# A change to a kernel

A Trainium2 kernel in raw Bass. Each change is traced through the code before it is run; then its result is given, and at the end why.

## The inputs

From the reference program:

~~~python
kernel_name = 'mk_early_fusion_d1_tok_img768_r4_19c204'
~~~

The reference program's inputs, by name, type and shape:

~~~text
x: float32 [16, 3, 96, 96]
txt: float32 [16, 77, 192]
L0_tok_proj_w: float32 [192, 768]
L0_tok_proj_b: float32 [192]
L0_attn_w_qkv: float32 [192, 576]
L0_attn_b_qkv: float32 [576]
L0_attn_scale: float32 [12]
L0_attn_w_proj: float32 [192, 192]
L0_attn_b_proj: float32 [192]
L0_ffn_posembed: float32 [16, 192]
L0_ffn_pos_w: float32 [192, 192]
L0_ffn_pos_b: float32 [192]
L0_ffn_gate_w: float32 [192, 192]
L0_ffn_gate_b: float32 [192]
L0_ffn_eg_w: float32 [16, 96, 192]
L0_ffn_eu_w: float32 [16, 96, 192]
L0_ffn_ed_w: float32 [16, 192, 192]
L0_ffn_sg_w: float32 [192, 384]
L0_ffn_su_w: float32 [192, 384]
L0_ffn_sd_w: float32 [384, 192]
L0_ffn_ln_g: float32 [192]
L0_ffn_ln_b: float32 [192]
L0_ffn_m1_w: float32 [192, 192]
L0_ffn_m1_b: float32 [192]
L0_ffn_m2_w: float32 [192, 192]
L0_ffn_m2_b: float32 [192]
~~~

## The kernel

This version passes the check below. Parts that the changes do not touch are left out, as marked.

~~~python
from contextlib import ExitStack
import concourse.bass as bass
from concourse import mybir
F32 = mybir.dt.float32
BF16 = mybir.dt.bfloat16
U16 = mybir.dt.uint16
ALU = mybir.AluOpType
ACT = mybir.ActivationFunctionType
AX_X = mybir.AxisListType.X
IMAGES, CHANNELS, SIDE, PATCH = 16, 3, 96, 16
PATCHES = (SIDE // PATCH) ** 2
TEXT = 77
TOK = PATCHES + TEXT
# ... lines 14 to 24 left out
GRP = 4
BPT = EXPERTS // GRP
COLS = GRP * TOP
TILE = 128
OCT = 16
PER = TILE // OCT
LO, HI = 16, D // 16
TILES = TOKENS // TILE
REST = TOKENS - TILES * TILE
PACK = TILE // REST
BANDS = EXPERTS // PACK
assert REST == OCT and PACK == PER
LOW_P = 32
CODE_K = 2 * PER + 1
# ... lines 39 to 45 left out
TABLE = 16 * PER * 2
LAST = BPT * TILES
AFTER = OCT * (LAST + 1)
# ... lines 49 to 61 left out
def attention_steps():
    at, used = {}, set()
    for i in range(2, IMAGES):
        step = max(at.get((i - 1, "turn_o"), -1) + 1, PERIOD * (i - 2))
        for stage in STAGES:
# ... lines 67 to 70 left out
            at[i, stage] = step
            used.add(step)
    return at
# ... lines 74 to 81 left out
PE_STAGE = {step: pair for pair, step in ATT_PE.items()}
OUT_STAGE = {step + 1: pair for pair, step in ATT_PE.items()}
MORE_STAGE = {}
for _pair, _step in ATT_MORE.items():
    MORE_STAGE.setdefault(_step, []).append(_pair)
def max_after():
    spots = {}
    for i in range(2, IMAGES):
        rounds = 2 * ROUNDS * (ATT_PE[i, "s2"] + 5 - 8) // OCT + 2 * (2 * ROUNDS)
        block, r = divmod(rounds, 2 * ROUNDS)
        spots[block, r // ROUNDS, r % ROUNDS] = i
    return spots
MAX_AFTER = max_after()
def stored_before(n):
    return [i for i in range(2, IMAGES) if -(-(ATT_PE[i, "turn_h"] + 1 - 15) // OCT) + 1 == n]
def bank_of(i, stage):
    k = NTH[i, stage] - 1
    return FIRST_BANKS[k % len(FIRST_BANKS)] if k < len(FIRST) else MISC_B
def octet(o):
    return OCT // QUADS * (o % QUADS) + o // QUADS
REST_LIST = [(0, "band", 1), (1, None, 0), (2, None, 1), (3, "band", 0)]
assert len(REST_LIST) == REST_UNITS
def units_of(m):
    first = [(0, None, 0), (1, None, 1)] if m == 0 else []
    return first + [(2 + GRP * m + j, GRP * m + j, None) for j in range(GRP)]
UNIT_SPOTS = {0: [5, 8, 11, 14], 1: [1, 3, 5, 8, 11, 14], 2: [5, 9, 13, 15], 3: [5, 9, 13, 15]}
TAIL_SPOTS = [5, 7, 9, 11]
GATE_SPOTS = {0: {1: (3, 0), 3: (3, 1)}, 1: {}, 2: {3: (0, 0), 7: (0, 1), 11: (1, 0)}, 3: {3: (1, 1), 7: (2, 0), 11: (2, 1)}}
# ... lines 110 to 119 stand in the diff
    at = {}
    for n in range(1, LAST + 2):
        t, g = tile_of(n)
        tm, units = (t if g else t - 1), units_of((g - 1) % BPT)
        if tm == 0:
            units = REST_LIST
        for (u, e, half), spot in zip(units, TAIL_SPOTS if n > LAST else UNIT_SPOTS[g]):
            at[OCT * n + spot] = (tm, u, e, half)
    return at
def gate_steps():
    at = {OCT * 0 + o: (1,) + pair for o, pair in REST_GATES.items()}
    for n in range(1, LAST + 1):
        t, g = tile_of(n)
        for o, (b, pair) in GATE_SPOTS[g].items():
            if g == 0 or t < TILES:
                at[OCT * n + o] = (t if g == 0 else t + 1, b, pair)
    return at
# ... lines 137 to 142 stand in the diff
LAST_BANKS = [GU_B, CODE_B, CODE_B + 1, LOOK_B[0]]
FINAL_PE_AT, FINAL_ACT_AT, FINAL_POOL_AT = final_steps(FINAL_PE), final_steps(FINAL_ACT), final_steps(FINAL_POOL)
EARLY_GATES = [(0, 0, 0), (1, 0, 0), (1, 0, 1), (1, 1, 0), (1, 1, 1)]
GU_USES = [("gate",) + use for use in EARLY_GATES]
GU_USES += [use for step, use in sorted([(s, ("gate",) + x) for s, x in GATE_AT.items()] +
                                        [(s, ("unit", x[0], x[1])) for s, x in UNIT_AT.items()])]
GU_NTH = {use: k + 1 for k, use in enumerate(GU_USES)}
MISC_USES = [("stage",) + pair for pair in FIRST]
MISC_USES += [use for step, use in sorted([(s, ("stage",) + x) for s, x in PE_STAGE.items()] +
                                          [(s, ("turn", n)) for s, n in TURN_AT.items()] +
                                          [(s, ("final",) + x) for s, x in FINAL_PE_AT.items()])]
MISC_NTH = {use: k + 1 for k, use in enumerate(MISC_USES)}
assert len(GU_NTH) == len(GU_USES) and len(MISC_NTH) == len(MISC_USES)
assert not set(UNIT_AT) & set(GATE_AT)
assert not set(TURN_AT) & set(PE_STAGE) and not set(FINAL_PE_AT) & set(PE_STAGE) and not set(FINAL_PE_AT) & set(TURN_AT)
def slots(slot):
    slot(0, 0)
    for t in range(1, TILES + 1):
        for g in range(BPT):
            slot(t, g)
def units_before(t):
    return 0 if t == 0 else REST_UNITS + UNITS * (t - 1)
def pairs_before(t, g):
    return 0 if t == 0 else BANDS // 2 + 2 * (BPT * (t - 1) + g)
def experts_of(n):
    return BANDS if n == 0 else GRP
# ... lines 169 to 174 left out
def build(nc, patches, txt, w_patch, b_patch, w_qk, scale, w_v, w_o, pos_t, w_pos, w_gate, b_gate, w_shared,
# ... lines 176 to 180 left out
    digit_d = nc.dram_tensor("digit_d", [2, 2, 2, TILE, COLS], BF16, kind="Internal").ap()
    with ExitStack() as ctx:
        def sb(name, shape, dt=F32):
            return ctx.enter_context(nc.sbuf_tensor(name, shape, dt))
        def sem(name):
            return ctx.enter_context(nc.semaphore(name))
# ... lines 187 to 190 left out
        wexp = sb("wexp", [TOP, 2, GRP, 2 * D])
        wdown = sb("wdown", [HALF, 2, GRP, 2, D])
        gatew = sb("gatew", [HALF + 1, 2, D])
        pe_col = sb("pe_col", [HALF, 2, EXPERTS])
        rows = sb("rows", [128, OCT, COLS], BF16)
# ... lines 196 to 199 left out
        place = sb("place", [128, PER // 2, 32])
# ... lines 201 to 229 left out
        keys = sb("keys", [TILE, BPT, GRP, D])
        keys_rest = keys[:, BPT - 1, 0:BANDS]
        vals = sb("vals", [TILE, 2, GRP, TOP])
        idx = sb("idx", [TILE, 2, GRP, TOP], U16)
        digits = sb("digits", [TILE, 2, COLS], U16)
        dcode = sb("dcode", [TILE, 2, 2, COLS], BF16)
        codew = sb("codew", [128, 128], BF16)
        code = sb("code", [TILE, 4, 2, COLS])
        ntop = sb("ntop", [TILE, 2, GRP])
        esum = sb("esum", [TILE, 2, GRP])
        einv = sb("einv", [TILE, 2, GRP])
        ew = sb("ew", [TILE, 2, GRP, TOP])
        looked_s = sb("looked_s", [TILE, 4, COLS])
        picked = sb("picked", [TILE, PICKS, COLS])
        xs = sb("xs", [TILE, GRP, TOP])
        xw = sb("xw", [TILE, GRP, TOP])
        xwt = sb("xwt", [TOP, GRP, TILE])
# ... lines 247 to 264 left out
        w_pos_s = early[0:HALF + 1, 512:512 + 2 * D].rearrange("p (k d) -> p k d", k=2)
        pos_s = early[0:HALF + 1, 896:896 + 2 * EXPERTS].rearrange("p (k e) -> p k e", k=2)
        scl = early[:, 928:928 + HEADS]
        pe_row = early[0:EXPERTS, 960:960 + D]
        pstat = early[0:EXPERTS, 1152:1156]
        codef = early[:, 1156:1156 + 128]
        placef = early[:, 1284:1284 + 144]
        spare = picked[:].rearrange("p a c -> p (a c)")
        nt_packed = spare[0:HALF + 1, 0:2 * BANDS * TILE].rearrange("p (k b e j) -> p k b e j", k=2, b=BANDS, e=PACK)
        embed_in, qk_in, v_in, mask_in_s, o_in, pe_in, consts_in = (sem("embed_in"), sem("qk_in"), sem("v_in"), sem("mask_in_s"),
                                                                    sem("o_in"), sem("pe_in"), sem("consts_in"))
        late_in, powers_in = sem("late_in"), sem("powers_in")
        weights_in = sem("even_weights_in"), sem("odd_weights_in")
        patch_in = sem("even_patch_in"), sem("odd_patch_in")
        text_in = sem("even_text_in"), sem("odd_text_in")
        zeroed, scaled_q, pe_max, pe_norm, gates_set = (sem("zeroed"), sem("scaled_q"), sem("pe_max"), sem("pe_norm"), sem("gates_set"))
        pe_mm, pe_exp, pe_col_ready, masked, placed_w = sem("pe_mm"), sem("pe_exp"), sem("pe_col_ready"), sem("masked"), sem("placed_w")
        att_done, misc_out, gu_out = sem("att_done"), sem("misc_out"), sem("gu_out")
        att_mean, att_square, att_var, att_rstd, att_norm = (sem("att_mean"), sem("att_square"), sem("att_var"), sem("att_rstd"),
                                                             sem("att_norm"))
        att_max, att_exp, att_rinv, att_o = sem("att_max"), sem("att_exp"), sem("att_rinv"), sem("att_o")
        tok_out, norm_out, normt_out = sem("tok_out"), sem("norm_out"), sem("normt_out")
        nt_gate_in, nt_mlp_in, resid_in, nt_rest_in, rest_out = (sem("nt_gate_in"), sem("nt_mlp_in"), sem("resid_in"),
                                                                 sem("nt_rest_in"), sem("rest_out"))
        packed, gated = sem("packed"), sem("gated")
        chains = sem("chain_first"), sem("chain_second")
        plain, ranked, coded, digits_out, rows_in = sem("plain"), sem("ranked"), sem("coded"), sem("digits_out"), sem("rows_in")
        inverted, weights_ready = sem("inverted"), sem("weights_ready")
        code_done, code_ready = sem("code_done"), sem("code_ready")
        table_in = sem("table_first_in"), sem("table_second_in")
        looked, looked_out, picked_ready, placed = sem("looked"), sem("looked_out"), sem("picked_ready"), sem("placed")
        scaled, weighted, x_turned = sem("scaled"), sem("weighted"), sem("x_turned")
        gate_up, half_hidden = sem("gate_up"), sem("half_hidden")
        hidden, downed = sem("hidden"), sem("downed")
        y_out, mean_ready, squared, var_ready, rstd_ready = (sem("y_out"), sem("mean_ready"), sem("squared"), sem("var_ready"),
                                                             sem("rstd_ready"))
        shift_ready, yn_ready, y_turned = sem("shift_ready"), sem("yn_ready"), sem("y_turned")
        tanh_ready, half_st1 = sem("tanh_ready"), sem("half_st1")
        m1_done, st1_ready, m2_done, fin_ready = sem("m1_done"), sem("st1_ready"), sem("m2_done"), sem("fin_ready")
        out_done, out_last = sem("out_done"), sem("out_last")
        code_low, picked_last, doubled = sem("code_low"), sem("picked_last"), sem("doubled")
        ZEROED, QK_IN, PE_IN, CONSTS, LATE = 14, 32, 64, 16, 16 * 10
        def code_base(n, a):
            return 64 * (n % 2) + LOW_P * a
        def turn_view(i, stage):
            return ps[0:HALF, bank_of(i, stage), 0:256].rearrange("p (k j) -> p k j", k=2)[:, :, 0:TOK]
        def expert_load(t, m):
            return 1 + 2 * (t - 1) + m // 2
        def stage_out(i, stage):
            return MISC_NTH["stage", i, stage]
        def keys_of(t, g, pair):
            return GU_NTH["gate", t, g, pair]
        with nc.Block() as block:
            @block.sync
            def _(sp):
# ... lines 320 to 324 left out
                def store_image(i):
                    at = slice(i * TOK, (i + 1) * TOK)
                    sp.wait_ge(att_norm, LN[i, "proj"])
                    sp.dma_start(tok_d[at, :], h2[:]).then_inc(tok_out, 16)
                    sp.dma_start(norm_d[at, :], hs[:]).then_inc(norm_out, 16)
# ... lines 330 to 336 left out
                    sp.dma_start(normt_d[:, :, at], hst[:]).then_inc(normt_out, 16)
# ... lines 338 to 343 left out
                    sp.wait_ge(tok_out, 16 * last_image(t) + 16)
                    many = REST if t == 0 else TILE
                    sp.dma_start(resid[0:many, :], tok_d[start(t):start(t) + many, :]).then_inc(resid_in, 16)
                def load_experts(first, par, used=0):
                    if used:
                        sp.wait_ge(gate_up, used)
                    sp.dma_start(wexp[:, par], w_exp[:, first:first + GRP, :]).then_inc(weights_in[par], 16)
                    if used:
                        sp.wait_ge(downed, used)
                    sp.dma_start(wdown[:, par], w_down[:, first:first + GRP, :, :]).then_inc(weights_in[par], 16)
                def build_table(t, part):
                    if t:
                        sp.wait_ge(norm_out, 16 * last_image(t) + 16)
                        sp.wait_ge(looked, OCT * block_no(t, 0) - OCT // 2 * (1 - part))
                        src = norm_d[start(t):start(t) + TILE, :]
                    else:
                        sp.wait_ge(rest_out, 16)
                        src = rest_d
                    src = src.rearrange("(q r j) (hi lo) -> r j hi q lo", q=QUADS, j=PER, lo=LO)
                    for r in range(2 * part, 2 * part + 2):
                        for j in range(PER):
                            sp.dma_start(table[HI * j:HI * (j + 1), QUADS * r:QUADS * (r + 1), LO * j:LO * (j + 1)],
                                         src[r, j]).then_inc(table_in[part], 16)
                def slot(t, g):
# ... lines 368 to 387 stand in the diff
                            load_image(i + 2)
                    if g == 2 and t < TILES:
                        sp.wait_ge(gated, pairs_before(t + 1, 0))
                        load_gate(t + 1)
                        sp.wait_ge(gate_up, units_before(t) + 2)
                        load_mlp(t + 1)
                    if (t, g) == (1, 0):
                        load_experts(0, 0, 1)
                        load_experts(GRP, 1, 1)
                    elif t and (t, g) != (1, 1):
                        load_experts(GRP * g, g % 2, units_before(t if g >= 2 else t - 1) + 2 + GRP * ((g + 2) % 4 + 1))
                    if g == 3:
                        sp.wait_ge(fin_ready, t)
                        load_resid(t)
                        if t < TILES:
                            build_table(t + 1, 0)
                sp.dma_start(patch[:, 0], patches[0]).then_inc(patch_in[0], 16)
                sp.dma_start(wpatch[:], w_patch).then_inc(embed_in, 16)
                sp.dma_start(text[PATCHES:TOK, 0, :], txt[0]).then_inc(text_in[0], 16)
                sp.dma_start(bpatch[:], b_patch).then_inc(embed_in, 16)
                sp.dma_start(wv[:], w_v).then_inc(v_in, 16)
                sp.dma_start(wo[:], w_o).then_inc(o_in, 16)
                load_image(1)
                sp.dma_start(codef[0:32], code_in[0:32, 0, :]).then_inc(late_in, 16)
# ... lines 412 to 430 left out
                build_table(0, 0)
                build_table(0, 1)
                load_experts(2 * GRP, 0)
                load_experts(3 * GRP, 1)
# ... lines 435 to 441 left out
            def _(dve):
# ... lines 443 to 451 left out
                nc.vector.tensor_tensor(
                    wqk[:, :, 0:HG, :].rearrange("p k c (h d) -> p k (c h) d", h=4),
                    wqk[:, :, 0:HG, :].rearrange("p k c (h d) -> p k (c h) d", h=4),
                    bass.AP(tensor=scl.tensor, offset=scl.offset,
                            ap=[list(scl.ap[0]), [0, 2], [1, HEADS], [0, 32]]), ALU.mult).then_inc(scaled_q, 1)
                dve.wait_ge(pe_mm, 1)
                nc.vector.tensor_reduce(pstat[:, 0:1], ps[0:EXPERTS, MISC_B, 0:D], AX_X, ALU.max, negate=True).then_inc(pe_max, 1)
                nc.vector.memset(rows[:], 1.0).then_inc(zeroed, 1)
# ... lines 460 to 462 left out
                nc.vector.tensor_scalar(pe_row, pe_row, pstat[:, 2:3], None, ALU.mult).then_inc(pe_norm, 1)
# ... lines 464 to 467 left out
                nc.vector.memset(ps[:, Y_B, 0:D], 0.0).then_inc(zeroed, 1)
                dve.wait_ge(pe_in, PE_IN)
                dve.wait_ge(pe_col_ready, 1)
                for e in range(EXPERTS):
                    for part in range(2):
                        nc.vector.tensor_scalar(wgate[0:HALF, part, e, :], gatew[0:HALF, part, :], pe_col[:, part, e:e + 1],
                                                None, ALU.mult).then_inc(gates_set, 1)
                def score_max(i):
                    for c in range(HG):
                        dve.wait_ge(misc_out, stage_out(i, f"s{c}"))
                        nc.vector.tensor_reduce(nmax[:, 4 * c:4 * c + 4], score[:, c], AX_X, ALU.max, negate=True).then_inc(att_max, 1)
                for i in range(2):
                    score_max(i)
                LAST_STEP = 2 * (2 * ROUNDS - 1) + 1
                def close_pair(pair):
                    dve.wait_ge(chains[pair], LAST_STEP)
                    dve.sem_clear(chains[pair])
                def close_block(n):
                    many, par = experts_of(n), n % 2
                    last = 1 if many > 2 else 0
                    dve.wait_ge(chains[last], LAST_STEP)
                    nc.vector.tensor_scalar(ntop[:, par, 0:many], vals[:, par, 0:many, 0], -1.0, None, ALU.mult)
                    if n:
                        dve.wait_ge(plain, n)
# ... lines 492 to 497 stand in the diff
                    many, par = experts_of(n), n % 2
                    from_keys = keys_rest if t == 0 else keys[:, g]
                    for pair in range(many // 2):
                        chain = chains[pair]
                        dve.wait_ge(gu_out, keys_of(t, g, pair))
                        if pair == 0 and n >= 2:
                            dve.wait_ge(weights_ready, n - 1)
                        done = 0
                        two = [2 * pair, 2 * pair + 1]
                        for r in range(ROUNDS):
                            at = slice(8 * r, 8 * r + 8)
                            for x, e in enumerate(two):
                                if r:
                                    dve.wait_ge(chain, done - 1 + x)
                                nc.vector.max(vals[:, par, e, at], from_keys[:, e, :]).then_inc(chain, 1)
                            done += 2
                            for x, e in enumerate(two):
                                dve.wait_ge(chain, done - 1 + x)
                                found = nc.vector.max_index(idx[:, par, e, at], vals[:, par, e, at], from_keys[:, e, :])
                                if r < ROUNDS - 1:
                                    nc.vector.match_replace(from_keys[:, e, :], vals[:, par, e, at], from_keys[:, e, :],
                                                            NEG).then_inc(chain, 1)
                            if r < ROUNDS - 1:
                                done += 2
# ... lines 522 to 530 left out
                    if n == LAST or t == 0:
                        close_block(n)
                slots(slot)
                def low_codes(o):
                    dve.wait_ge(code_done, OCT * LAST + o + 1)
                    if o < 4:
                        dve.wait_ge(picked_ready, OCT * LAST + o - 3)
                    nc.vector.tensor_scalar(code[:, o % 4, 1, :], ps[:, CODE_B + 1, 0:COLS], 0.0, None, ALU.max).then_inc(code_low, 1)
                def pick(o):
                    dve.wait_ge(looked, OCT * LAST + o + 1)
                    if o % QUADS == 0:
                        dve.wait_ge(placed, QUADS * LAST + (o - PICKS) // QUADS + 1)
                    dve.wait_ge(code_low, o + 1)
                    nc.vector.tensor_tensor(picked[:, o % PICKS, :], ps[:, LOOK_B[o % 2], 0:COLS], code[:, o % 4, 1, :],
                                            ALU.mult).then_inc(picked_last, 1)
                def hide_last(j):
# ... lines 547 to 552 left out
                    for c in range(2):
                        ins = nc.vector.scalar_tensor_tensor(place_of[:, c], tanh_of[:, c], 1.0, gu[:, 0, c], ALU.add, ALU.mult)
                    ins.then_inc(doubled, 1)
                    dve.wait_ge(doubled, j + 1)
                    nc.vector.tensor_tensor(place_of, place_of, gu[:, 1], ALU.mult).then_inc(hidden, 1)
# ... lines 558 to 562 left out
                dve.wait_ge(placed, QUADS * LAST + QUADS)
                dve.wait_ge(inverted, LAST + 1)
                dve.wait_ge(x_turned, LAST)
                for e in range(GRP):
                    ins = nc.vector.scalar_tensor_tensor(xw[:, e, :], ps[:, XG_B, e * TOP:(e + 1) * TOP], einv[:, LAST % 2, e:e + 1],
                                                         ew[:, LAST % 2, e, :], ALU.mult, ALU.mult)
# ... lines 569 to 572 left out
                nc.vector.scalar_tensor_tensor(st1[0:HALF], zt[:], 1.0, st1[0:HALF], ALU.add, ALU.mult).then_inc(st1_ready, 1)
# ... lines 574 to 576 left out
                nc.vector.scalar_tensor_tensor(fin[:], ps[:, MISC_B, 0:D], 0.5, resid[:], ALU.mult, ALU.add).then_inc(fin_ready, 1)
            @block.scalar
            def _(act):
                def attend_out(i, stage):
# ... lines 581 to 590 left out
                    if stage == "k":
                        for j in range(4):
                            at = slice(32 * j, 32 * j + 32)
                            ins = nc.scalar.activation(kz[at, :, j, :], ps[at, bank, 0:HG * TOK].rearrange("p (c j) -> p c j", c=HG),
# ... lines 595 to 644 left out
                def turned_out(n):
                    many = experts_of(n)
# ... lines 647 to 649 left out
                def prepare(n):
                    act.wait_ge(ranked, n + 1)
                    if n:
                        act.wait_ge(digits_out, 16 * n)
                    w = experts_of(n) * TOP
                    nc.scalar.activation(dcode[:, :, 1, 0:w], digits[:, :, 0:w], ACT.Copy).then_inc(plain, 1)
                def exponentials(n, e):
                    par = n % 2
                    if e == 0 and n >= 2:
                        act.wait_ge(weighted, n - 1)
                    ins = nc.scalar.activation(ew[:, par, e, :], vals[:, par, e, :], ACT.Exp, bias=ntop[:, par, e:e + 1],
                                               accum_out=esum[:, par, e:e + 1])
                    if e == experts_of(n) - 1:
                        ins.then_inc(weights_ready, 1)
                def code_out(n, o):
                    act.wait_ge(code_done, OCT * n + o + 1)
                    if n == LAST:
                        act.wait_ge(looked, OCT * n + o - 3)
                    elif n or o >= 4:
                        act.wait_ge(picked_ready, OCT * n + o - 3)
                    w = experts_of(n) * TOP
                    if n < LAST:
                        nc.scalar.activation(code[:, o % 4, :, 0:w], ps[:, CODE_B:CODE_B + 2, 0:w], ACT.Relu).then_inc(code_ready, 1)
                    else:
                        nc.scalar.activation(code[:, o % 4, 0, :], ps[:, CODE_B, 0:COLS], ACT.Relu).then_inc(code_ready, 1)
                def looked_up(n, o):
                    w = experts_of(n) * TOP
                    act.wait_ge(looked, OCT * n + o + 1)
                    if n or o >= 4:
                        act.wait_ge(picked_ready, OCT * n + o - 3)
                    nc.scalar.activation(looked_s[:, o % 4, 0:w], ps[:, LOOK_B[o % 2], 0:w], ACT.Copy).then_inc(looked_out, 1)
                def step_work(step):
                    n, o = divmod(step, OCT)
                    if step - 1 in UNIT_AT:
                        activate(*UNIT_AT[step - 1][0:3])
                    if step - 1 in GATE_AT:
                        keys_out(*GATE_AT[step - 1])
                    if 0 < n <= LAST + 1 and o == 1:
                        scale_out(n - 1)
                    if step - 1 in TURN_AT:
                        turned_out(TURN_AT[step - 1])
                    if step in OUT_STAGE:
# ... lines 692 to 701 stand in the diff
                    n = block_no(t, g)
                    for o in range(OCT):
                        if n < LAST:
                            looked_up(n, o)
                        if o + 2 < OCT:
                            code_out(n, o + 2)
                        elif n < LAST:
                            code_out(n + 1, o + 2 - OCT)
                        step_work(OCT * n + o)
                def activate(tm, u, e):
                    width = REST if tm == 0 and e is None else TILE
                    act.wait_ge(gate_up, units_before(tm) + u + 1)
                    if u >= 2 or tm:
                        act.wait_ge(hidden, units_before(tm) + u - 1)
                    gu = ps[0:HALF, GU_B, :].rearrange("p (a c j) -> p a c j", a=2, c=2)
                    if width == TILE:
                        nc.scalar.activation(tanh_s[:, u % 2], gu[:, 0], ACT.Tanh, scale=0.5)
                        nc.scalar.activation(gu_s[:, u % 2], gu, ACT.Copy).then_inc(gu_out, 1)
                    else:
                        nc.scalar.activation(tanh_s[:, u % 2, :, 0:width], gu[:, 0, :, 0:width], ACT.Tanh, scale=0.5)
                        for a in range(2):
                            ins = nc.scalar.activation(gu_s[:, u % 2, a, :, 0:width], gu[:, a, :, 0:width], ACT.Copy)
                        ins.then_inc(gu_out, 1)
                def scale_out(n):
# ... lines 726 to 729 left out
                    for e in range(experts_of(n)):
# ... lines 731 to 738 left out
                def final(t, what):
                    if what == "y":
                        y_taken(t)
                    if what == "square":
# ... lines 743 to 795 left out
                for r in range(PER // 2):
                    nc.scalar.activation(place[:, r, PER * r:PER * r + PER],
                                         placef[:, OCT - 1:OCT - 1 + 128].rearrange("p (j o) -> p j o", o=OCT)[:, :, 0],
                                         ACT.Copy).then_inc(placed_w, 1)
                prepare(0)
                for e in range(BANDS):
                    exponentials(0, e)
# ... lines 803 to 809 left out
                turned_out(LAST)
# ... lines 811 to 815 left out
                for what in ("y", "square", "norm", "zt", "st1"):
                    final(TILES, what)
            @block.gpsimd
            def _(pool):
                def attend(i, stage):
                    if stage in ("embed", "proj"):
                        k = 0 if stage == "embed" else 1
                        pool.wait_ge(misc_out, stage_out(i, stage))
                        nc.gpsimd.tensor_scalar(stat[:, k, 1:2], stat[:, k, 0:1], -1.0 / D, 0.0, ALU.mult, ALU.add).then_inc(att_mean, 1)
                    if stage == "mix":
# ... lines 826 to 831 left out
                        nc.gpsimd.tensor_tensor(o_s[:].rearrange("p (h d) -> p h d", h=HEADS), mix[:, :, 0:DH],
                                                bass.AP(tensor=rinv[:].tensor, offset=rinv[:].offset,
                                                        ap=[list(rinv[:].ap[0]), [1, HEADS], [0, DH]]), ALU.mult).then_inc(att_o, 1)
                def attend_more(i, stage):
                    if stage in ("embed", "proj"):
# ... lines 837 to 839 left out
                        nc.gpsimd.tensor_scalar(stat[:, k, 2:3], stat[:, k, 2:3], 1.0 / D, EPS1, ALU.mult, ALU.add).then_inc(att_var, 1)
# ... lines 841 to 843 left out
                        nc.gpsimd.tensor_scalar((hs if k else xn)[:], h2[:] if k else h[:, i % 2, :], stat[:, k, 1:2], stat[:, k, 3:4],
                                                ALU.add, ALU.mult).then_inc(att_norm, 1)
                def hide(tm, u, e):
# ... lines 847 to 851 left out
                    w = slice(0, width)
                    nc.gpsimd.tensor_tensor(prod_s[:, u % 2, :, w], gu_s[:, u % 2, 0, :, w], gu_s[:, u % 2, 1, :, w],
                                            ALU.mult).then_inc(half_hidden, 1)
                    pool.wait_ge(half_hidden, 2 * before + 1)
                    nc.gpsimd.tensor_tensor(turned_s[:, u % 2, :, w], prod_s[:, u % 2, :, w], tanh_s[:, u % 2, :, w],
                                            ALU.mult).then_inc(half_hidden, 1)
# ... lines 858 to 860 left out
                def pack():
                    pool.wait_ge(misc_out, stage_out(0, "turn_h"))
                    pool.wait_ge(pe_col_ready, 1)
                    for k in range(2):
                        t_ap, p_ap = hst[:, k, 0:REST], pe_col[:, k, :]
                        nc.gpsimd.tensor_tensor(
                            nt_packed[0:HALF, k].rearrange("p b e j -> p (b e) j"),
                            bass.AP(tensor=t_ap.tensor, offset=t_ap.offset, ap=[list(t_ap.ap[0]), [0, EXPERTS], [1, REST]]),
                            bass.AP(tensor=p_ap.tensor, offset=p_ap.offset, ap=[list(p_ap.ap[0]), [1, EXPERTS], [0, REST]]),
                            ALU.mult).then_inc(packed, 1)
                def square(n):
                    pool.wait_ge(plain, n + 1)
                    w = slice(0, experts_of(n) * TOP)
                    nc.gpsimd.tensor_tensor(dcode[:, :, 0, w], dcode[:, :, 1, w], dcode[:, :, 1, w], ALU.mult).then_inc(coded, 1)
                def weigh(n):
                    par, e = n % 2, slice(0, experts_of(n))
                    pool.wait_ge(scaled, n + 1)
                    if n:
                        pool.wait_ge(x_turned, n)
                    nc.gpsimd.tensor_tensor(xw[:, e], xs[:, e], ew[:, par, e], ALU.mult).then_inc(weighted, 1)
                def invert(n):
                    par, many = n % 2, experts_of(n)
                    pool.wait_ge(weights_ready, n + 1)
                    nc.gpsimd.tensor_tensor(einv[:, par, 0:many], esum[:, par, 0:many], powers[:, 4:4 + many], ALU.pow).then_inc(inverted, 1)
                def step_work(step):
                    n, o = divmod(step, OCT)
                    if 0 < n <= LAST + 1 and o == 1:
# ... lines 888 to 895 stand in the diff
                        attend(*OUT_STAGE[step])
                    for pair in MORE_STAGE.get(step, ()):
                        attend_more(*pair)
                    if step in FINAL_POOL_AT:
                        final(*FINAL_POOL_AT[step])
                def slot(t, g):
                    n = block_no(t, g)
                    w = slice(0, experts_of(n) * TOP)
                    for o in range(OCT):
                        if n == LAST:
                            step_work(OCT * n + o)
                            continue
                        pool.wait_ge(looked_out, OCT * n + o + 1)
                        if (n or o >= PICKS) and o % QUADS == 0:
                            pool.wait_ge(placed, QUADS * n + (o - PICKS) // QUADS + 1)
                        nc.gpsimd.tensor_tensor(picked[:, o % PICKS, w], looked_s[:, o % 4, w], code[:, o % 4, 1, w],
                                                ALU.mult).then_inc(picked_ready, 1)
                        step_work(OCT * n + o)
                def final(t, step):
                    if step == 0:
                        pool.wait_ge(y_out, t + 1)
                        nc.gpsimd.tensor_scalar(st[:, 1:2], st[:, 0:1], -1.0 / D, 0.0, ALU.mult, ALU.add).then_inc(mean_ready, 1)
                    if step == 1:
                        pool.wait_ge(squared, t + 1)
                        nc.gpsimd.tensor_scalar(st[:, 3:4], st[:, 2:3], 1.0 / D, EPS2, ALU.mult, ALU.add).then_inc(var_ready, 1)
# ... lines 921 to 923 left out
                        nc.gpsimd.tensor_tensor(st[:, 5:6], st[:, 1:2], st[:, 4:5], ALU.mult).then_inc(shift_ready, 1)
                    if step == 2:
                        pool.wait_ge(tanh_ready, t + 1)
                        nc.gpsimd.tensor_tensor(zt[:], zt[:], st1[0:HALF], ALU.mult).then_inc(half_st1, 1)
# ... lines 928 to 948 left out
                square(0)
# ... lines 950 to 954 left out
            def _(pe):
                def attend(i, stage):
# ... lines 957 to 961 left out
                    elif k > len(FIRST_BANKS):
# ... lines 963 to 1017 left out
                            ins = nc.tensor.matmul(ps[0:TOK, bank, hd * (DH + 1):(hd + 1) * (DH + 1)], probt[:, hd, :], v[:, hd, :],
                                                   start=True, stop=True)
                        ins.then_inc(att_done, 1)
                    if stage == "proj":
                        pe.wait_ge(misc_out, stage_out(i, "turn_o"))
                        if i == 0:
                            pe.wait_ge(o_in, 16)
                        for x in range(2):
                            nc.tensor.matmul(whole, ot[:, x, :], wo[:, x, :], start=(x == 0), stop=False)
                        nc.tensor.matmul(whole, ident[0:TOK, 0:TOK], h[:, par, :], start=False, stop=True).then_inc(att_done, 1)
                def gate(t, g, pair):
                    bank = MISC_B if (t, g, pair) in EARLY_GATES else GU_B
                    pe.wait_ge(gu_out, keys_of(t, g, pair) - 1)
                    if (g, pair) == (0, 0):
                        pe.wait_ge(nt_gate_in, 16 * t)
                    for k in range(2):
                        ins = nc.tensor.matmul(ps[:, bank, 0:2 * D], nt_gate[0:HALF + k, k, :],
                                               wgate[0:HALF + k, k, GRP * g + 2 * pair:GRP * g + 2 * pair + 2, :],
                                               start=(k == 0), stop=(k == 1))
                    ins.then_inc(gated, 1)
                def gate_rest():
                    pe.wait_ge(packed, 2)
                    for band in range(BANDS):
                        for k in range(2):
                            ins = nc.tensor.matmul(ps[:, MISC_B, band * D:(band + 1) * D], nt_packed[0:HALF + k, k, band],
# ... lines 1043 to 1049 stand in the diff
                    if n == LAST and o:
                        pe.wait_ge(code_low, o)
                    w = slice(0, experts_of(n) * TOP)
                    for a in range(2):
                        at = slice(code_base(n, a), code_base(n, a) + CODE_K)
                        ins = nc.tensor.matmul(ps[:, CODE_B + a, w], codew[at, :], rows[at, octet(o), w], start=True, stop=True)
                    ins.then_inc(code_done, 1)
                def look(n, o):
                    w = slice(0, experts_of(n) * TOP)
                    if tile_of(n)[1] == 0 and o in (0, OCT // 2):
                        pe.wait_ge(table_in[1 if o else 0], TABLE * tile_of(n)[0] + TABLE)
                    pe.wait_ge(code_ready, OCT * n + o + 1)
                    if n == LAST and o >= 2:
                        pe.wait_ge(picked_last, o - 1)
                    elif n or o >= 2:
                        pe.wait_ge(looked_out, OCT * n + o - 1)
                    ins = nc.tensor.matmul(ps[:, LOOK_B[o % 2], w], table[:, o, :], code[:, o % 4, 0, w], start=True, stop=True)
                    ins.then_inc(looked, 1)
                def put(n, r):
                    if r == 0 and n:
                        pe.wait_ge(scaled, n)
                    if n == LAST:
                        pe.wait_ge(picked_last, QUADS * (r + 1))
                    else:
                        pe.wait_ge(picked_ready, OCT * n + QUADS * (r + 1))
                    w = slice(0, experts_of(n) * TOP)
# ... lines 1076 to 1080 left out
                def turn_x(n):
                    pe.wait_ge(misc_out, MISC_NTH["turn", n] - 1)
                    pe.wait_ge(weighted, n + 1)
                    for e in range(experts_of(n)):
                        ins = nc.tensor.transpose(ps[0:TOP, MISC_B, e * TILE:(e + 1) * TILE], xw[:, e, :], ident[:])
                    ins.then_inc(x_turned, 1)
                def up(tm, u, e, half, bank=GU_B):
# ... lines 1088 to 1098 left out
                    elif e is not None and (e % GRP == 0):
                        pe.wait_ge(misc_out, MISC_NTH["turn", block_no(tm, e // GRP)])
                        pe.wait_ge(weights_in[e // GRP % 2], 32 * expert_load(tm, e // GRP) + 32)
                    if bank == GU_B:
                        pe.wait_ge(gu_out, GU_NTH["unit", tm, u] - 1)
                    for a in range(2):
                        for c in range(2):
                            wide = REST if rest_tile and e is None else TILE
                            at = a * D + c * HALF
# ... lines 1108 to 1112 left out
                            elif e == "band":
                                for x in range(PACK):
                                    own = slice(x * REST, (x + 1) * REST)
                                    ins = nc.tensor.matmul(dst[:, own], wexp[:, x // GRP, x % GRP, at:at + HALF], xwt[:, half, own],
                                                           start=True, stop=True)
                            else:
                                ins = nc.tensor.matmul(dst, wexp[:, e // GRP % 2, e % GRP, at:at + HALF], xwt[:, e % GRP, :],
                                                       start=True, stop=True)
                    ins.then_inc(gate_up, 1)
                def down(tm, u, e, half):
# ... lines 1123 to 1132 left out
                    for x in range(many):
                        for c in range(2):
                            if e is None:
                                w = wsdown[:, 2 * half + c, :]
                            elif rest_tile:
                                w = wdown[:, x // GRP, x % GRP, c, :]
                            else:
                                w = wdown[:, e // GRP % 2, e % GRP, c, :]
                            own = slice(x * REST, (x + 1) * REST) if rest_tile else slice(0, TILE)
                            ins = nc.tensor.matmul(ps[0:REST if rest_tile else TILE, Y_B, 0:D], source[:, c, own], w,
# ... lines 1143 to 1164 left out
                def step_work(step):
                    n, o = divmod(step, OCT)
                    if 0 < n <= LAST + 1 and o == 0:
                        put(n - 1, OCT // QUADS - 1)
                    if n <= LAST and o % QUADS == 2 and o > 2:
# ... lines 1170 to 1182 left out
                def slot(t, g):
                    n = block_no(t, g)
                    for o in range(OCT):
# ... lines 1186 to 1188 left out
                        elif n < LAST:
# ... lines 1190 to 1208 left out
                pe.wait_ge(placed_w, 1 + PER // 2)
# ... lines 1210 to 1217 left out
                put(LAST, OCT // QUADS - 1)
# ... lines 1219 to 1221 left out
                turn_x(LAST)
# ... lines 1223 to 1228 left out
def kernel(**inputs):
# ... lines 1230 to 1233 left out
    g = {k: np.asarray(v) for k, v in inputs.items()}
    f32 = np.float32
    def halves(w, b=None, rows=None):
        a = np.zeros((rows or HALF + (b is not None), 2, w.shape[1]), f32)
# ... lines 1238 to 1258 left out
    for a, n in enumerate((HI, LO)):
        for c in range(PER * n):
            at = LOW_P * a + c // n
            code[at, a, c], code[at + PER, a, c], code[LOW_P * a + 2 * PER, a, c] = -1.0, 2.0 * (c % n), 1.0 - (c % n) ** 2
# ... lines 1263 to 1280 left out
    for name, a in arrays.items():
# ... lines 1282 to 1288 left out
~~~

## The check

Each version is built for the chip and then run in the instruction-level simulator with its race detector on. The run must end, and the outputs must be finite and agree with the reference within bounds. A version can fail by a data race, a semaphore race, a deadlock, NaN or inf, wrong values, a read of memory that it has not written, or a refusal by the build. The simulator fills memory that was never written with NaN and refuses most reads of bytes that still belong to an earlier tile.

## Change 1, to the kernel above

~~~diff
--- before.py
+++ after.py
@@ -110,10 +110,14 @@
 REST_GATES = {3: (2, 0), 7: (2, 1)}
 TURN = 3
 DOWN_LAG = 4
-PREPARE = 11
+PREPARE, PREPARE_LATE = 8, 11
 FINAL_PE = {9: 0, 11: 1, 15: 2}
 FINAL_ACT = {3: "y", 4: "square", 6: "norm", 10: "zt", 12: "st1", 16: "out"}
 FINAL_POOL = {3: 0, 4: 1, 12: 2, 17: 3}
+def prepare_steps():
+    at = {OCT * (n - 1) + (PREPARE_LATE if n > LAST - 8 else PREPARE): n for n in range(1, LAST)}
+    at[OCT * (LAST - 1) + PREPARE_LATE + 1] = LAST
+    return at
 def block_no(t, g):
     return 0 if t == 0 else BPT * (t - 1) + g + 1
 def unit_steps():
@@ -137,6 +141,8 @@
 def final_steps(offsets):
     return {OCT * block_no(t + 1, 1) + o: (t, what) for t in range(TILES + 1) for o, what in offsets.items()}
 UNIT_AT = unit_steps()
+PREPARE_AT = prepare_steps()
+EXP_AT = {step + 1 + e: (n, e) for step, n in PREPARE_AT.items() for e in range(GRP)}
 GATE_AT = gate_steps()
 TURN_AT = {OCT * (n + 1) + TURN: n for n in range(LAST + 1)}
 LAST_UNITS = [UNIT_AT[AFTER + spot] for spot in TAIL_SPOTS]
@@ -368,20 +374,30 @@
                     n = block_no(t, g)
                     w = experts_of(n) * TOP
                     sp.wait_ge(coded, n + 1)
-                    sp.dma_start(digit_d[n % 2].rearrange("a k p c -> p (a k) c")[:, :, 0:w],
-                                 dcode[:].rearrange("p a k c -> p (a k) c")[:, :, 0:w]).then_inc(digits_out, 16)
-                    sp.wait_ge(digits_out, 16 * n + 16)
-                    if n >= 2:
-                        sp.wait_ge(code_done, OCT * n - OCT)
-                    for a in range(2):
-                        for k in range(2):
-                            at = code_base(n, a) + PER * k
-                            sp.dma_start(rows[at:at + PER, :, 0:w],
-                                         digit_d[n % 2, a, k].rearrange("(o t) c -> t o c", o=OCT)[:, :, 0:w]).then_inc(rows_in, 16)
-                    if t == 0:
-                        build_table(1, 0)
-                    elif g == 0:
-                        build_table(t, 1)
+                    if n < LAST:
+                        sp.dma_start(digit_d[n % 2].rearrange("a k p c -> p (a k) c")[:, :, 0:w],
+                                     dcode[:].rearrange("p a k c -> p (a k) c")[:, :, 0:w]).then_inc(digits_out, 16)
+                        sp.wait_ge(digits_out, 16 * n + 16)
+                        if n >= 2:
+                            sp.wait_ge(code_done, OCT * n - OCT)
+                        for a in range(2):
+                            for k in range(2):
+                                at = code_base(n, a) + PER * k
+                                sp.dma_start(rows[at:at + PER, :, 0:w],
+                                             digit_d[n % 2, a, k].rearrange("(o t) c -> t o c", o=OCT)[:, :, 0:w]).then_inc(rows_in, 16)
+                        if t == 0:
+                            build_table(1, 0)
+                        elif g == 0:
+                            build_table(t, 1)
+                    else:
+                        for o in range(OCT):
+                            if o == 0:
+                                sp.wait_ge(code_done, OCT * n - OCT)
+                            own = slice(PER * octet(o), PER * octet(o) + PER)
+                            for a in range(2):
+                                for k in range(2):
+                                    at = code_base(n, a) + PER * k
+                                    sp.dma_start(rows[at:at + PER, octet(o), :], dcode[own, a, k, :]).then_inc(rows_in, 16)
                     for i in stored_before(n):
                         store_image(i)
                         if i + 2 < IMAGES:
@@ -492,6 +508,11 @@
                     src = idx[:, par, 0:many].rearrange("p e r -> p (e r)")
                     nc.vector.tensor_scalar(digits[:, 0, 0:many * TOP], src, 4, None, ALU.logical_shift_right)
                     nc.vector.tensor_scalar(digits[:, 1, 0:many * TOP], src, LO - 1, None, ALU.bitwise_and).then_inc(ranked, 1)
+                    if n == LAST:
+                        dve.wait_ge(ranked, n + 1)
+                        dve.wait_ge(digits_out, 16 * n)
+                        nc.vector.tensor_tensor(dcode[:, :, 0, :], digits[:], digits[:], ALU.mult)
+                        nc.vector.tensor_scalar(dcode[:, :, 1, :], digits[:], 1.0, None, ALU.mult).then_inc(coded, 1)
                     dve.sem_clear(chains[last])
                 def slot(t, g):
                     n = block_no(t, g)
@@ -692,10 +713,12 @@
                         attend_out(*OUT_STAGE[step])
                     for pair in MORE_STAGE.get(step, ()):
                         attend_more(*pair)
-                    if o == PREPARE and n < LAST:
-                        prepare(n + 1)
-                    if o > PREPARE and o - PREPARE <= experts_of(n + 1) and n < LAST:
-                        exponentials(n + 1, o - PREPARE - 1)
+                    if step in PREPARE_AT and PREPARE_AT[step] < LAST:
+                        prepare(PREPARE_AT[step])
+                    if step in PREPARE_AT and PREPARE_AT[step] == LAST:
+                        act.wait_ge(ranked, LAST + 1)
+                    if step in EXP_AT:
+                        exponentials(*EXP_AT[step])
                     if step in FINAL_ACT_AT:
                         final(*FINAL_ACT_AT[step])
                 def slot(t, g):
@@ -888,8 +911,8 @@
                         weigh(n - 1)
                     if o == 2 and n <= LAST:
                         invert(n)
-                    if o == PREPARE and n < LAST:
-                        square(n + 1)
+                    if step in PREPARE_AT and PREPARE_AT[step] < LAST:
+                        square(PREPARE_AT[step])
                     if step - 1 in UNIT_AT:
                         hide(*UNIT_AT[step - 1][0:3])
                     if step in OUT_STAGE:
@@ -1043,7 +1066,9 @@
                                                    gatew[0:HALF + k, k, :], start=(k == 0), stop=(k == 1))
                     ins.then_inc(gated, 1)
                 def make_code(n, o):
-                    if o == 0:
+                    if n == LAST:
+                        pe.wait_ge(rows_in, 64 * n + 64 * (o + 1))
+                    elif o == 0:
                         pe.wait_ge(rows_in, 64 * n + 64)
                     if n or o:
                         pe.wait_ge(code_ready, OCT * n + o)
~~~

### Trace

1. The hunks in order.
 - Constants: `PREPARE` goes from 11 to 8, `PREPARE_LATE` is 11, and `prepare_steps()` is new.
 - Tables: `PREPARE_AT` and `EXP_AT` are new.
 - SP `slot`: for `n == LAST` the trip through `digit_d` is replaced by 64 DMAs from `dcode` to `rows`, all on `rows_in`.
 - DVE `close_block`: for LAST, DVE writes `dcode` and increments `coded`.
 - ACT `step_work`: table lookups drive `prepare` and `exponentials`; for LAST only a wait on `ranked` remains of `prepare`.
 - Pool `step_work`: `square` runs only for blocks below LAST.
 - PE `make_code`: for LAST it waits on `rows_in` once per octet.

2. Numbers. TOKENS is 16·(36+77) = 1808, so TILES = 14 and REST = 16. `UNIT_SPOTS` and `slot` use four groups, so BPT = 4 and LAST = 56. PER = 8, OCT = 16.

3. `prepare_steps`: n = 1 gives step 8, n = 48 gives 47·16+8 = 760, n = 49 gives 48·16+11 = 779, n = 55 gives 54·16+11 = 875, and LAST gives 55·16+12 = 892. `EXP_AT` gives four steps after each: 9..12 for n = 1, 876..879 for n = 55, 893..896 for LAST. No keys collide. Step 896 is block 56, o = 0, which ACT's `slot` runs. Pool's `invert(56)` comes at o = 2 and waits `weights_ready` 57, so the late fourth exponential is in time.

4. Does the earlier `prepare` deadlock ACT? At step 16(n-1)+8 ACT waits `ranked` n+1, so DVE must finish ranking block n, perhaps while already starting n+1. The tightest gate is for block 4t+1: made at o = 3 and 7 of block 4t-1, with keys taken by ACT at o = 4 and 8. `prepare(4t)` sits at o = 8 of that block, and `keys_out` precedes `prepare` in `step_work`. `max_after` puts `score_max(i)` at DVE block (s-3)/16 + 2. A max inside block n therefore has s below about 16(n-1)+3, and its ACT output at s+1 comes before step 8. Where `close_block(n-1)` sits in the next slot is in lines 522 to 530, left out; the printed margin covers the first rounds of that slot. No cycle shows.

5. Counts on `plain`: `prepare(0)` plus n = 1..55 gives 56. `close_block(56)` waits `plain` 56 before overwriting `digits`, and that is reached. Pool waits `plain` n+1 only for n up to 55. These agree.

6. DVE writes to `dcode`. `dve.wait_ge(ranked, n + 1)` is 57, which covers the `digits` writes just issued. The Trainium skill warns that a same-engine read-after-write on the Vector engine needs such a wait. `dve.wait_ge(digits_out, 16 * n)` is 896, the 56 stores of blocks 0..55, so old `dcode` contents have been read out. Those stores followed `coded` 56, so Pool's squares are finished too. `coded` is then raised to 57 by DVE, strictly after Pool's 56 increments. Two engines increment it, but in a forced order. Values: hi is below 12 and lo below 16, so squares are at most 225, exact in bf16. Shapes are [128, 2, COLS] on all sides, with 16-bit SBUF operands. This place holds.

7. Layout of the direct copy. Before, `"(o t) c -> t o c"` put token 8·o'+t in `rows[at+t, o']`. Now `own` is the eight partitions from `PER * octet(o)`, written to `rows[at:at+8, octet(o)]`. At o = 0, octet is 0; at o = 15, `octet` picks the last one. The a, k order matches `"p (a k) c"`. The data would be right once landed.

8. Can the DMA overwrite rows still being read? `sp.wait_ge(code_done, OCT * n - OCT)` is 880, i.e. blocks 0..54 coded. LAST uses parity 0, last used by block 54. That closes the overwrite question.

9. Which increments can meet the new PE waits? SP issues, with no wait after o = 0, 16·4 = 64 DMAs, each `.then_inc(rows_in, 16)`. Base is 64·56 = 3584. PE waits 3648 for o = 0, 3712 for o = 1, about 4096 in the middle at o = 7, and 4608 for o = 15. Only the last equals the full total. For o = 0 the wait asks for 64 counts out of 1024 that may be arriving at once. The question is whether the four DMAs of octet 0 are the only ones that can supply them.

10. Nothing makes them so. Octet 1's DMAs are issued right behind with the same semaphore, and no wait separates them. The Trainium skill (DMA page) says completion is not FIFO per issuing engine, and that two in-flight DMAs sharing a semaphore let an intermediate wait pass before the earlier one has landed. Each copy covers eight partitions, so several engines take part, and the remaining counts are posted immediately by the sequencer (16 − k, eight if k = 8). Eight issued DMAs can thus post 64 with no data landed. The wait at 3648 is therefore satisfiable by increments of octets 1, 2 and so on. The same holds for every wait up to o = 14.

11. Did the earlier form have this shape? There, `make_code` waited once per block for 64n+64, the total of its four DMAs. The next block's DMAs needed `coded` n+2, which needed `prepare(n+1)` on ACT in block n. That stands behind `code_out(n, ...)` and hence behind the satisfied wait. So block batches were separated; the new octets are not.

12. That separation also weakens at the edge. LAST's `coded` 57 no longer comes through ACT. It needs `prepare(55)` (step 875, in block 54) and DVE's ranking, and SP needs `code_done` 880. None of the printed waits requires PE to have passed `make_code(55, 0)` and its wait at 3584. Block 55's four copies may be in flight while LAST's begin, so that wait too can be met by foreign increments. SP's other waits in slot 55 concern `gate_up` and `downed` of earlier units.

13. Consequence beyond the semaphore: `rows[at, octet(o), w]` as the matmul's moving operand may be read before its bytes land, which is also a data race on SBUF. The root is the ambiguous wait. Related places remain sound: `code_ready` pacing in `make_code` is unchanged, and `digit_d` is simply unused for LAST.

14. Weighing: the schedule tables, `dcode` handover and layout hold. The fault is the cumulative waits on `rows_in` over 64 unseparated DMAs. It is structural, present on every schedule, and met at the LAST block or at block 55's wait. The forecast is that the detector reports a semaphore race on `rows_in`; a data race on `rows` is the second possibility.

Verdict before the run: it fails with a semaphore race (chance of passing: 10 in 100).

### Result

The version failed with a semaphore race.

~~~text
SemaphoreRace: PE (I-40465) waits for semaphore $153 rows_in >= 3648, which can be met by SP (I-1516) (incremented it to 3600), SP (I-1517) (incremented it to 3616), SP (I-1518) (incremented it to 3632), SP (I-1519) (incremented it to 3648) and also by SP (I-1544) (incremented it to 4048), SP (I-1545) (incremented it to 4064), SP (I-1546) (incremented it to 4080), SP (I-1547) (incremented it to 4096): on hardware the wait may pass after either.
~~~

## Trying a fix

Steps 9 and 10 found this. PE's 3648 is `make_code(56, 0)`; SP I-1516 to I-1519 are octet 0's copies, I-1544 to I-1547 (4048 to 4096) octet 7's, all on `rows_in`. Each octet needs its own semaphore, which also clears step 12's wait at 3584.

~~~diff
--- before.py
+++ after.py
@@ -310,4 +310,5 @@
         out_done, out_last = sem("out_done"), sem("out_last")
         code_low, picked_last, doubled = sem("code_low"), sem("picked_last"), sem("doubled")
+        octet_in = [sem(f"octet_in_{o}") for o in range(OCT)]
         ZEROED, QK_IN, PE_IN, CONSTS, LATE = 14, 32, 64, 16, 16 * 10
         def code_base(n, a):
@@ -398,5 +399,5 @@
                                 for k in range(2):
                                     at = code_base(n, a) + PER * k
-                                    sp.dma_start(rows[at:at + PER, octet(o), :], dcode[own, a, k, :]).then_inc(rows_in, 16)
+                                    sp.dma_start(rows[at:at + PER, octet(o), :], dcode[own, a, k, :]).then_inc(octet_in[o], 16)
                     for i in stored_before(n):
                         store_image(i)
@@ -1068,5 +1069,5 @@
                 def make_code(n, o):
                     if n == LAST:
-                        pe.wait_ge(rows_in, 64 * n + 64 * (o + 1))
+                        pe.wait_ge(octet_in[o], 64)
                     elif o == 0:
                         pe.wait_ge(rows_in, 64 * n + 64)
~~~

Each of the 16 semaphores receives only its octet's four increments of 16, so a wait for 64 needs all four copies; `rows_in` ends at 3584, the total for blocks 0 to 55. The new risk is the semaphore count: the printed declarations name 90, so 16 more should fit below 256 if few are reserved. A second fault in the earlier `prepare` steps or the DVE writes of `dcode` could still show, but their printed waits hold. Chance of passing: 84 in 100.

The patched version passed the check.

The run confirms that one semaphore per octet lets the change pass the simulator's check; the patched version was not run on a chip. The patch cures the fault without an added wait, keeps the 64 direct copies overlapping, and gives up only 16 more semaphores. The try's "also clears step 12's wait at 3584" is false: that wait was already protected. The printed lines show no other place to mend.

## Why change 1 failed

The deciding rule is in the Trainium skill's DMA page: an intermediate value of a semaphore shared by DMAs in flight does not show which has landed. Before the change PE waited for the total of a block's four copies, and the next block's copies came only after ACT's `prepare`, behind `code_out` and so behind that wait. A chip could be harmed (not run): `make_code` could read stale `rows`.

The trace in hindsight. The cause was reached; steps 9 and 10 decided it. Step 12 is false in "None of the printed waits requires PE to have passed `make_code(55, 0)`": SP's slot 55 calls `load_experts(GRP * g, ...)`, which waits `downed` for `units_before(14) + 6`. That sixth unit goes up at block 54, o = 14; ACT's `activate` follows at o = 15, after `code_out(55, 0)` at o = 14, which waits for that code. Hide and down follow it, though some of their lines are left out. Step 12's conclusion that block 55's four copies may be in flight while LAST's begin falls with it, as does step 14's "or at block 55's wait". Step 4 rested partly on left-out lines; the passing run settles its deadlock doubt for the simulator. Step 13's early read of `rows` is likely, not named; the patched version removes it.

To carry over. When one batch of DMAs with a single final wait is split into pieces that are consumed separately, check that each wait asks for the full total of every DMA that may be in flight on its semaphore; otherwise each piece needs its own semaphore or a wait before the next is issued.
